# A change to a kernel

A Trainium2 kernel in raw Bass for eight cores. Each change is traced through the code before it is run; then its result is given, and at the end why.

## The inputs

From the reference program:

~~~python
kernel_name = 'mk_vit_tower_d1_tok_img256_r4_ca8fe8'
~~~

The reference program's inputs, by name, type and shape, before any split over the cores:

~~~text
x: float32 [16, 1, 224, 224]
L0_tok_W: float32 [64, 64]
L0_tok_b: float32 [64]
L0_attn_Wk: float32 [64, 64]
L0_attn_Wq: float32 [64, 64]
L0_attn_Wv: float32 [64, 64]
L0_attn_Wlr: float32 [64, 1]
L0_attn_blr: float32 [1]
L0_attn_Ws: float32 [2, 64, 64]
L0_attn_bs: float32 [2, 64]
L0_ffn_ln1_w: float32 [64]
L0_ffn_ln2_w: float32 [64]
L0_ffn_wq: float32 [64, 64]
L0_ffn_wk: float32 [32, 64]
L0_ffn_wv: float32 [32, 64]
L0_ffn_wo: float32 [64, 64]
L0_ffn_router_w: float32 [8, 64]
L0_ffn_w1: float32 [8, 170, 64]
L0_ffn_w2: float32 [8, 64, 170]
L0_ffn_w3: float32 [8, 170, 64]
~~~

## The kernel

This version passes the check below. Parts that the changes do not touch are left out, as marked.

~~~python
from contextlib import ExitStack
import numpy as np
import concourse.bass as bass
from concourse import mybir
F32 = mybir.dt.float32
F32R = mybir.dt.float32r
BF16 = mybir.dt.bfloat16
ALU = mybir.AluOpType
ACT = mybir.ActivationFunctionType
AX = mybir.AxisListType
IMAGES = 16
CORES = 8
OWN = IMAGES // CORES
SIDE = 28
TOK = SIDE * SIDE
TP = 112
NT = TOK // TP
D = 64
PATCH = 8
NH, NKV, HD = 4, 2, 16
# ... lines 21 to 26 left out
PAIR_W = 2 * MAIN + TAIL_W
CHUNKS = [(0, 4), (4, 7)]
HALF = IMAGES * TOK // 2
WIDE = 512
GROUP_W = [WIDE] * (HALF // WIDE) + [HALF % WIDE]
GROUPS = len(GROUP_W)
GROUP_AT = [sum(GROUP_W[:g]) for g in range(GROUPS)]
CHUNK = 128
BANK = 512
def key_chunks(qt):
    keys, n = (qt + 1) * TP, -(-(qt + 1) * TP // BANK)
    return [(k * keys // n, (k + 1) * keys // n) for k in range(n)]
FILLS = sum(len(key_chunks(qt)) for qt in range(NT)) * NH
# ... lines 40 to 54 stand in the diff
C_FOLD = C_DEN + 128
C_LOW64 = C_FOLD + 64
C_LOW32 = C_LOW64 + 1
C_MAXROW = C_LOW32 + 1
C_RANK = C_MAXROW + NH
C_ALL = C_RANK + NT * NE
F_TOK, F_KV, F_W1, F_W1T, F_KT, F_COLS = 0, D, 3 * D, 4 * D, 5 * D, 7 * D
F_BTOK, F_B0, F_B1, F_BLR, F_WLR = range(F_COLS, F_COLS + 5)
F_ALL = F_COLS + 5
# ... lines 64 to 70 stand in the diff
            src = (out * 2 + r // 64) * HD + d
            low = part % 2 if out < 2 else part // 2
            c[src, (C_SELL if low else C_SELH) + out * 128 + r] = 1
    for p in range(PAIRS):
        for r in range(128):
            e = 2 * p + r // 64
            c[e, C_PAIR + p * 128 + r] = 1
            c[32 + e, C_PAIR + p * 128 + r] = 1
    for r in range(128):
        c[32 * (r // 32) + HD, C_DEN + r] = 1
    c[:, C_FOLD:C_FOLD + 64] = np.concatenate([np.eye(64), np.eye(64)])
# ... lines 82 to 85 left out
    c[:, C_RANK:C_RANK + NT * NE] = np.tile(np.arange(NE, 0, -1), NT)
# ... lines 87 to 92 left out
    inv = 1.0 / 10000.0 ** (np.arange(0, HD, 2, dtype=np.float32) / HD)
    freqs = np.outer(np.arange(TOK, dtype=np.float32), inv)
    emb = np.concatenate([freqs, freqs], -1)
    sign = np.where(np.arange(HD) < HD // 2, -1, 1).astype(np.float32)
    cos = np.tile(np.cos(emb).T, (NH + NKV, 1))
    sin = np.tile((np.sin(emb) * sign).T, (NH + NKV, 1))
    return c, np.stack([cos, sin], 1).astype(np.float32)
# ... lines 100 to 106 left out
        ins.then_inc(self.sem, 1)
        self.eng.wait_ge(self.sem, self.base + self.n)
def vit_block(nc, A):
    ctx = ExitStack()
    with ctx:
        def sb(name, shape, dt=F32):
            return ctx.enter_context(nc.sbuf_tensor(name, shape, dt))
        def sem(name):
            return ctx.enter_context(nc.semaphore(name))
        con = sb("con", [128, C_ALL])
# ... lines 117 to 124 stand in the diff
        nws = sb("nws", [128, 2, D + 1])
        wq_pair = sb("wq_pair", [128, 128])
        centre = sb("centre", [128, D])
        ln_bias = sb("ln_bias", [128, 2])
        NV = NKV * HD
        NA = 2 * QK
        NB = NE
        araw = sb("araw", [128, NA + NV])
        attnw = sb("attnw", [128, NA + NV])
        rraw = sb("rraw", [128, NB])
# ... lines 135 to 153 left out
        rows = [TP, NT, D]
        st = each("st", [TP, 8, NT])
        st2 = sb("st2", [TP, 8, NT])
        kx = each("kx", [Q_ROWS, NKV, TOK], F32R)
# ... lines 158 to 166 left out
        wide = lambda name: first(name, [128, WIDE])
# ... lines 168 to 176 left out
        hsq, logv, rs1 = [[wide(f"{n}_{k}") for k in range(2)] for n in ("hsq", "logv", "rs1")]
        error, dz2f, dsum, dz1f = [wide(n) for n in ("error", "dz2f", "dsum", "dz1f")]
        si2, t2, si2m, u2 = [wide(n) for n in ("si2", "t2", "si2m", "u2")]
        alr_rows = first("alr_rows", [128, 2 * HALF // CHUNK])
        si1, u1 = [[wide(f"{n}_{k}") for k in range(2)] for n in ("si1", "u1")]
        t1, si1m = wide("t1"), wide("si1m")
# ... lines 183 to 185 left out
        own_mid = [first(f"own_mid{i}", rows) for i in range(OWN)]
        own_sq = [first(f"own_sq{i}", rows) for i in range(OWN)]
        first_room.close()
        h2, x2 = each("h2", rows), each("x2", rows)
        qx = each("qx", [Q_ROWS, NH, TOK], F32R)
        pv = each("pv", [128, TOK])
        yn = sb("yn", [128, TOK])
        sq2 = sb("sq2", rows)
# ... lines 194 to 214 left out
        zz = sb("zz", [128, 2, 448])
        zacc = sb("zacc", [128, TOK])
        P = ctx.enter_context(nc.psum_tensor("P", [128, 8, BANK], F32))
        B_DZ, B_Z1, B_KMV, B_Z2, B_DA, B_XS = 0, 2, 3, 4, 5, 6
        GRAD_AT = BANK // 2
        flat = P[:, :, :].rearrange("p b n -> p (b n)")
# ... lines 221 to 227 left out
        def in_turn(order, **stages):
            for name in order:
                next(stages[name], None)
            for stage in stages.values():
# ... lines 232 to 235 left out
        def second_pass(recall, memory, prepare, residual, maxima, shift, scores, after, route, spread, experts, finish):
            in_turn(ATTENTION_TURN, o=recall(), m=memory(), p=prepare(0), q=prepare(1), d=residual(), x=maxima(0), u=shift(0),
# ... lines 238 to 240 left out
        signals = {
            "loaded": "each of FIRST_LOADS has landed",
            "own_in": "the patch weights and this core's own patches have landed",
            **{f"patch_in{k}": f"sync: part {k} of all images' patches has landed" for k in range(PATCH_LOADS)},
            "later_loaded": "each of LATER_LOADS has landed",
            "pool_set": "Pool: one memset done (Pool's own order)",
            "first_set": "Pool: the memsets that the first stage reads are done",
            "set_done": "Pool: the remaining memsets are done",
            "dve_steps": "DVE: one step of a chain of dependent DVE instructions done",
            "bias_ps": "PE: mean of the patch bias",
            "fold_w_ps": "PE: both layers' weights folded with the key projection",
# ... lines 252 to 258 stand in the diff
            "hsq_ready": "ACT: their squares",
            "var_ps": "PE: variance of each token, on every feature's row",
            "log_ready": "ACT: ln(variance + eps)",
            "rs1_ready": "ACT: 1 / standard deviation",
            "x1f_ready": "DVE: normalised tokens, over the group's patches",
            "own_ps": "PE: own image's tokens, token-major",
            "own_saved": "ACT: the same in SBUF",
            "own_var": "DVE: their variance",
            "own_rstd": "Pool: their 1 / standard deviation",
            "own_ready": "DVE: own image's normalised tokens",
# ... lines 269 to 271 left out
            "early_ps": "PE: the tokens' part of layer 2's pre-activation (odd counts), of the error (even counts)",
            "kmv_ps": "PE: keys - values + silu of layer 1",
# ... lines 274 to 280 left out
            "dsum_ready": "DVE: the same with the skip path's part",
            "slope1": "DVE: layer 1's slope",
            "grad_added": "DVE: group g's part of the weight gradients, added in SBUF",
            "dz1_ready": "DVE: layer 1's gradient, feature-major",
            "xs_turned": "PE: tokens (odd counts), silu of layer 1 (even counts) turned to rows",
            "xs_saved": "ACT: those rows in SBUF",
            "alr_ready": "ACT: tanh of the learning-rate logits",
            "dz_turned": "PE: a layer's gradient turned to rows",
            "dz_saved": "DVE: those rows times the learning rate",
# ... lines 290 to 292 left out
            "nws_ready": "DVE: updated weights and biases",
# ... lines 294 to 299 left out
            "attnw_ready": "ACT: the attention's weights times its norm's",
# ... lines 301 to 314 left out
            "h2_saved": "DVE: an image's part of it in SBUF",
            "rest_ps": "PE: a chunk of the normalised tokens, token-major",
            "rest_saved": "ACT: an image's part of it in SBUF",
            "qx_zero": "Pool: rows below the queries zeroed",
            "smax_ps": "PE: one block of masked scores",
            "smax_read": "DVE: its row maximum",
            "max_ready": "DVE: all row maxima of an image",
            "mxt_ps": "PE: a chunk's maxima as rows",
            "mrow_act": "ACT: one head's maxima row, chunk 0",
            "mrow_dve": "DVE: one head's maxima row, chunk 1",
            "st_ps": "PE: two heads' shifted scores, keys on partitions",
            "exp_done": "ACT: their exponentials",
            "diag_done": "Pool: future keys of a diagonal block zeroed",
            "pv_ps": "PE: a piece's weighted values and sums",
            "pv_saved": "ACT: a chunk of them in SBUF",
            "den_ps": "PE: each head's sum on all its rows",
# ... lines 331 to 342 left out
            "xmh_ready": "ACT: its high part",
# ... lines 344 to 347 left out
            "wt_ready": "DVE: the experts' weights by token",
            "wt_ps": "PE: the same turned to rows",
            "wth_ready": "ACT: their high part",
# ... lines 351 to 355 left out
            "bw_ps": "PE: a pair's routing weights on its rows",
            "bw_saved": "ACT: the same in SBUF",
            "y_ps": "PE: w2 products of a pair",
            "z_ready": "DVE: w2 products times routing weights",
            "z_added": "Pool: pairs summed so far (4 a chunk)",
            "fold_ps": "PE: both experts of each pair summed, token rows",
# ... lines 362 to 364 left out
        S = {name: sem(name) for name in signals}
        in_prepare = {
            "qk_ps": "PE: queries and keys of a chunk, then values",
            "rope_read": "DVE: a chunk's two products with cos and sin",
            "rope_done": "DVE: their sum",
            "qkh_ready": "ACT: its high part",
            "qkl_ready": "DVE: its low part",
            "v_saved": "ACT: the values in SBUF",
            "spread0_ps": "PE: chunk 0 of two heads' rows",
            "spread1_ps": "PE: chunk 1 of two heads' rows",
            "rows0_ready": "chunk 0 of those rows in SBUF",
# ... lines 376 to 383 stand in the diff
            return 4 * i + (0 if c else 2)
        def spread_bank(i, o):
            return 4 * i + (2 if o == 1 else 0)
        OWN_FROM = 4
        OWN_BANK = [4 + (OWN_FROM + 2 + i) % 4 for i in range(OWN)]
        SHIFT_BANK = 6
        SPREAD_BANK = [4, 0]
        XT_BANK = B_DZ
        H_BANK = [B_Z2, B_KMV]
        QUERY_BANK = [B_Z1, 1]
# ... lines 394 to 397 left out
        def spread_rows(eng, copy, i, o, c):
            dst, first, b = kx[i] if o == 2 else qx[i], 0 if o == 2 else 2 * o, spread_bank(i, o) + c
            eng.wait_ge(SP[i][f"spread{c}_ps"], o + 1)
            copy(dst[0:64, first, tok_cols(c)], P[0:64, b, 0:width(c)])
            copy(dst[0:64, first + 1, tok_cols(c)],
                 P[64:128, b, 0:width(c)]).then_inc(SP[i][f"rows{c}_ready"], 1)
# ... lines 404 to 406 left out
        for k in range(2 * PAIRS):
            part = slice(k * PAIR_W, (k + 1) * PAIR_W)
            SPLIT.append((mraw[:, part], wmh[:, part], wml[:, part], 1))
        FIRST_LOADS = ((fraw[:], A["fw"]), (con[:, 0:C_FIRST], A["con"][:, 0:C_FIRST]), (ws[:], A["ws"]))
        LATER_LOADS = ((con[:, C_FIRST:], A["con"][:, C_FIRST:]), (rope[:], A["rope"]), (wq_pair[:], A["wq"]),
# ... lines 412 to 433 left out
        def _(pool):
# ... lines 435 to 438 left out
            for i in range(OWN):
                settings += [(v1[i][:], 0.0), (mx[i][:], 0.0), (kx[i][64:, :, :].bitcast(F32), 1.0),
# ... lines 441 to 448 left out
            half = con[0:TP, C_HALF:C_HALF + NT]
# ... lines 450 to 457 left out
            def recall():
                pool.wait_ge(S["nws_ready"], 1)
                for k in range(OWN):
                    nc.gpsimd.memset(qx[k][64:, :, :].bitcast(F32), 0.0).then_inc(S["qx_zero"], 1)
# ... lines 462 to 466 left out
            def residual():
                pool.wait_ge(S["qx_zero"], OWN)
                pool.wait_ge(SP[1]["qkl_ready"], 2)
# ... lines 470 to 472 left out
                    pool.wait_ge(S["xrs_ready"], 2 + c + 1)
                    if c:
                        pool.wait_ge(S["xln_ready"], c)
                    nc.gpsimd.tensor_tensor(xln[:, cols], xc[:, cols], rs_ln[:, cols], ALU.mult).then_inc(S["xln_ready"], 1)
                pool.wait_ge(S["xln_ready"], 2)
                yield
            def maxima(i):
                yield
            def shift(i):
# ... lines 482 to 487 stand in the diff
                        for hp in range(2):
                            pool.wait_ge(S["exp_done"], i * 22 + 2 * n + hp + 1)
                            d = pt[0:TP, (11 * i + n) % 2, 2 * hp:2 * hp + 2, kb * TP:(kb + 1) * TP]
                            nc.gpsimd.affine_select(out=d, in_=d, compare_op=ALU.is_ge, fill=0.0, base=0,
                                                    pattern=[[0, 2], [1, TP]], channel_multiplier=-1
                                                    ).then_inc(S["diag_done"], 1)
                    yield
            def after(i):
                for k in range(2):
# ... lines 497 to 505 left out
            def experts(j):
                for n in range(27):
                    if n % 3 == 2 and n > 2:
# ... lines 509 to 518 left out
                        before = zz[:, 0, 0:w] if p == 1 else zacc[:, cols]
                        ins = nc.gpsimd.tensor_tensor(zacc[:, cols], before, zz[:, g % 2, 0:w], ALU.add)
# ... lines 521 to 525 left out
        def _(pe):
            mm = nc.tensor.matmul
            def transposes(src, rows, b, ready):
                for c, (t0, t1) in enumerate(CHUNKS):
                    for t in range(t0, t1):
                        last = nc.tensor.transpose(P[0:rows, b + c, (t - t0) * TP:(t - t0 + 1) * TP],
# ... lines 532 to 535 left out
            mm(P[:, 4, 0:1], con[:, C_MEAN:C_MEAN + 128], fraw[:, F_BTOK:F_BTOK + 1],
               start=True, stop=True).then_inc(S["bias_ps"], 1)
            for l in range(2):
                last = mm(P[:, 5, l * D:(l + 1) * D], fraw[0:D, F_KT:F_KT + 2 * D], ws[0:D, l, 0:D], start=True, stop=True)
            last.then_inc(S["fold_w_ps"], 1)
            mm(P[0:D, 6, 0:D], con[0:D, C_LESS0:C_LESS0 + D], fraw[0:D, F_KV:F_KV + D],
               start=True, stop=True).then_inc(S["less0_ps"], 1)
            def tiled(b, lhs, rhs, ready):
                for t in range(NT):
                    last = mm(P[0:TP, b, t * D:(t + 1) * D], lhs(t), rhs, start=True, stop=True)
# ... lines 546 to 551 left out
            def same_half(bank, weights, moving, g, first, last):
                for r in halves:
                    ins = mm(P[r, bank, 0:GROUP_W[g]], weights(r), moving[r, :], start=first, stop=last)
                return ins
            def other_half(bank, weights, moving, g, first, last):
                for k, r in enumerate(halves):
                    ins = mm(P[halves[1 - k], bank, 0:GROUP_W[g]], weights[r, :], moving[r, :], start=first, stop=last)
# ... lines 559 to 566 left out
            def variances(g):
# ... lines 568 to 572 left out
                same_half(4 + g % 4, lambda r: con[r, C_MEAN + r.start:C_MEAN + r.stop], hsq[g % 2][:, 0:GROUP_W[g]], g, True,
# ... lines 574 to 584 left out
            def to_rows(src, g, banks, at, weights, turned_back):
                for j in range(GROUP_W[g] // CHUNK):
                    for k, r in enumerate(halves):
                        for c in halves:
                            tok = slice(j * CHUNK + c.start, j * CHUNK + c.stop)
                            last = mm(P[c, banks[k], at + j * D:at + (j + 1) * D], src[r, tok], weights(r),
                                      start=True, stop=True)
                last.then_inc(S[turned_back], 1)
            def gradient(g):
# ... lines 594 to 596 left out
                for t in range(n):
                    for c in halves:
                        for k, r in enumerate(halves):
                            last = mm(P[c, B_DZ + 1 - k, GRAD_AT:GRAD_AT + 2 * D], xs_rows[g % 2][r, t, c],
# ... lines 601 to 664 left out
            mm(P[:, B_DA, 0:D], wk_less0[0:D, :], gsum[0:D, 0:D], start=True, stop=True)
            mm(P[:, B_DA + 1, 0:D], wk_less0[:], gsum[:, D:2 * D], start=True, stop=True)
            for l in range(2):
                for half in range(2):
                    last = mm(P[half * D:(half + 1) * D, BIAS_BANK, l:l + 1], gsum[0:1, l * D:(l + 1) * D], ident[0:1, 0:1],
# ... lines 670 to 672 left out
            def by_image(bank, weights, moving, c, first=True, last=True):
                for r in halves:
                    ins = mm(P[r, bank, 0:width(c)], weights(r), moving[r, tok_cols(c)], start=first, stop=last)
# ... lines 676 to 689 left out
            def memory():
# ... lines 691 to 693 left out
                for c, (t0, t1) in enumerate(CHUNKS):
# ... lines 695 to 699 left out
                    by_image(VAR_BANK + c, lambda r: con[r, C_MEAN + r.start:C_MEAN + r.stop], xsq, c).then_inc(S["xvar_ps"], 1)
                yield
                pe.wait_ge(S["attnw_ready"], 1)
                for c in range(2):
# ... lines 704 to 709 left out
                    for k in range(2):
                        for i, r in enumerate(halves):
                            last = mm(P[0:QK, qk_bank(i, c) + k, 0:width(c)], attnw[r, k * QK:(k + 1) * QK],
                                      xa[r, tok_cols(c)], start=True, stop=True)
                            if k:
                                last.then_inc(SP[i]["qk_ps"], 1)
# ... lines 716 to 718 left out
            def prepare(i):
                b = 4 * i
                S = SP[i]
# ... lines 722 to 726 left out
                for t in range(NT):
                    last = mm(P[0:TP, b + 2, t * NV:(t + 1) * NV], xa[halves[i], t * TP:(t + 1) * TP], attnw[halves[i], NA:NA + NV],
# ... lines 729 to 734 left out
                for o in range(3):
                    for c in range(2):
# ... lines 737 to 741 left out
                        if o == 2:
                            pe.wait_ge(S[f"rows{c}_ready"], 1)
                        bank = spread_bank(i, o) + c
                        mm(P[:, bank, 0:width(c)], sel[0:QK, o, :], qkh[i][:, tok_cols(c)], start=True, stop=False)
                        mm(P[:, bank, 0:width(c)], sel[0:QK, 3 + o, :], qkl[i][:, tok_cols(c)], start=False,
                           stop=True).then_inc(S[f"spread{c}_ps"], 1)
                    yield
            def residual():
                for c, (t0, t1) in enumerate(CHUNKS):
                    pe.wait_ge(SP[1][f"rows{c}_ready"], 2)
                    pe.wait_ge(S["xln_ready"], c + 1)
                    for t in range(t0, t1):
                        last = nc.tensor.transpose(P[0:TP, REST_BANK + c, (t - t0) * 128:(t - t0 + 1) * 128],
                                                   xln[:, t * TP:(t + 1) * TP], ident)
                    last.then_inc(S["rest_ps"], 1)
# ... lines 757 to 785 stand in the diff
            def shift(i):
                for c, (t0, t1) in enumerate(CHUNKS):
                    if c == 0:
                        pe.wait_ge(S["smax_read"], FILLS * i + EARLY_FILLS)
                    else:
                        pe.wait_ge(S["max_ready"], i + 1)
                    if i:
                        pe.wait_ge(S["pv_saved"], c + 1)
                    else:
                        pe.wait_ge(S["rest_saved"], 2 * OWN)
                    for t in range(t0, t1):
                        last = mm(P[64:96, SHIFT_BANK + c, (t - t0) * TP:(t - t0 + 1) * TP], mx[i][:, t, :],
                                  ident[0:TP, 0:TP], start=True, stop=True)
# ... lines 799 to 819 stand in the diff
                    if q0 == kb * TP:
                        pe.wait_ge(S["diag_done"], 14 * i + 2 * kb + 2)
                    c = n >= EARLY_PIECES
                    for h in range(NH):
# ... lines 824 to 837 stand in the diff
                    pe.wait_ge(S["smax_read"], FILLS * OWN)
                pe.wait_ge(S["pv_saved"], 2 * i + 2)
                for c in range(2):
                    mm(P[:, DEN_BANK[i] + c, 0:width(c)], con[:, C_DEN:C_DEN + 128], pv[i][:, tok_cols(c)], start=True,
                       stop=True).then_inc(S["den_ps"], 1)
                yield
                pe.wait_ge(S["yn_ready"], 2 * i + 2)
                if i:
                    pe.wait_ge(S["wts_ready"], 2)
                tiled(b, lambda t: yn[:, t * TP:(t + 1) * TP], wo[:], S["wo_ps"])
                yield
            def route(i):
# ... lines 850 to 854 left out
                for t in range(NT):
                    last = mm(P[0:TP, b, t * 2 * NE:(t + 1) * 2 * NE], xm[i][:, t * TP:(t + 1) * TP], wr[:],
# ... lines 857 to 863 left out
            def experts(j):
                def up(n):
                    c, p, k = n // 12, n // 3 % 4, n % 3
                    m = TAIL_W if k == 2 else MAIN
                    for b, ready, freed in ((2, "h1_ps", "silu_done"), (4, "h3_ps", "hh_ready")):
                        if n >= 2:
                            pe.wait_ge(S[freed], 24 * j + n - 1)
                        elif n == 0 and b == 2 and not j:
                            pe.wait_ge(S["exp_done"], 22 * OWN)
                        if n == 0 and b == 2:
                            pe.wait_ge(S["xm_ready"], 2 * j + 2)
                        elif n == 0 and b == 4:
# ... lines 876 to 881 left out
                        for w in (wmh, wml):
                            last = mm(P[0:m, b + n % 2, 0:width(c)], w[:, o:o + m], xm[j][:, tok_cols(c)],
                                      start=(w is wmh), stop=(w is wml))
                        last.then_inc(S[ready], 1)
                def down(g):
# ... lines 887 to 893 left out
                    mm(P[:, 7, 0:w], selp[:, p, :], wts[j][:, tok_cols(c)], start=True,
# ... lines 895 to 898 left out
                    elif not j:
                        pe.wait_ge(S["den_log"], 2 * OWN)
                    for e in range(2):
                        mm(P[64 * e:64 * e + 64, 6, 0:w], w2[:, 3 * p + e, :], hh[:, g % 2, e, 0:w], start=True,
                           stop=False)
                    for e in range(2):
                        last = mm(P[64 * e:64 * e + 64, 6, 0:w], w2[64 * e:64 * e + TAIL, 3 * p + 2, :],
# ... lines 906 to 913 left out
            def finish(j):
                for c, (t0, t1) in enumerate(CHUNKS):
# ... lines 916 to 921 left out
                    for t in range(t0, t1):
                        last = mm(fold_out(end, c, t - t0), zacc[:, t * TP:(t + 1) * TP],
                                  con[:, C_FOLD:C_FOLD + 64], start=True, stop=not end)
                    if end:
                        pe.wait_ge(S["z_ready"], 8 * OWN)
                        for t in range(t1 - t0):
                            last = mm(fold_out(end, c, t), zz[:, 1, t * TP:(t + 1) * TP],
                                      con[:, C_FOLD:C_FOLD + 64], start=False, stop=True)
# ... lines 930 to 933 left out
        def _(act):
            copy = lambda out, in_: nc.scalar.activation(out, in_, ACT.Copy)
            def evacuate(dst, rows, b, ps, ready, i, per, n, S=S):
                for c in range(2):
                    act.wait_ge(S[ps], i * per + n + c)
                    copy(dst[0:rows, tok_cols(c)], P[0:rows, b + c, 0:width(c)]).then_inc(S[ready], 1)
# ... lines 940 to 947 left out
            def rows_saved(dst, first, at, w, n, skip=0):
                act.wait_ge(S["xs_turned"], n)
                m = w // CHUNK
                rows = dst[:, 0:2 * m, first + skip:first + D].rearrange("p (h j) f -> p h j f", h=2)
                copy(rows, row_tiles(at, w)[:, :, :, skip:]).then_inc(S["xs_saved"], 1)
# ... lines 953 to 1046 left out
            def prepare(i):
                if i:
                    yield
                for c in range(2):
                    act.wait_ge(SP[i]["rope_done"], c + 1)
                    copy(qkh[i][:, tok_cols(c)], qk[i][:, tok_cols(c)]).then_inc(SP[i]["qkh_ready"], 1)
# ... lines 1053 to 1056 left out
                act.wait_ge(SP[i]["qk_ps"], 3)
                copy(v1[i][:, :, :, 0:HD], P[0:TP, 4 * i + 2, 0:NT * NV].rearrange("p (t g d) -> p t g d", g=NKV, d=HD)
                     ).then_inc(SP[i]["v_saved"], 1)
# ... lines 1060 to 1073 left out
            def shift(i):
                act.wait_ge(S["mxt_ps"], 2 * i + 1)
                for h in range(NH):
                    nc.scalar.activation(qx[i][64:96, h, tok_cols(0)], P[64:96, SHIFT_BANK, 0:width(0)], ACT.Copy,
                                         scale=con[64:96, C_MAXROW + h:C_MAXROW + h + 1]
                                         ).then_inc(S["mrow_act"], 1)
                yield
                yield
            def scores(i):
                def saved(c, pieces):
                    act.wait_ge(S["pv_ps"], 11 * i + pieces)
# ... lines 1085 to 1092 stand in the diff
                        m = 22 * i + 2 * n + hp
                        act.wait_ge(S["st_ps"], m + 1)
                        b = (m % 2) * 2
# ... lines 1096 to 1104 stand in the diff
                    cols = tok_cols(c)
                    act.wait_ge(S["den_ps"], 2 * i + c + 1)
                    nc.scalar.activation(yn[:, cols], P[:, DEN_BANK[i] + c, 0:width(c)], ACT.Ln).then_inc(S["den_log"], 1)
                    act.wait_ge(S["den_log"], 2 * i + c + 1)
                    nc.scalar.activation(yn[:, cols], yn[:, cols], ACT.Exp, scale=-1.0).then_inc(S["rden_ready"], 1)
                yield
            def route(i):
                if i:
                    act.wait_ge(S["wts_ready"], 2 * i)
                evacuate(xmh, 128, AFTER_BANK[i], "xd2_ps", "xmh_ready", i, 2, 1)
# ... lines 1115 to 1143 left out
        def _(dve):
# ... lines 1145 to 1149 left out
            def variance(src, centre, var, link, st, sq, xc=None):
                if centre:
                    link(V.reduce_sum(st[:, 0, :], src, axis=AX.X))
                    link(V.scalar_tensor_tensor(xc, over_tiles(st[:, 0, :]), -1.0 / D, src, ALU.mult, ALU.add))
                    src = xc
                link(V.tensor_tensor(sq, src, src, ALU.mult))
                link(V.reduce_sum(st[:, 5, :], sq, axis=AX.X))
                V.tensor_scalar(st[:, 2, :], st[:, 5, :], 1.0 / D, EPS_LN if centre else EPS_RMS, ALU.mult,
                                ALU.add).then_inc(var, 1)
            dve.wait_ge(S["loaded"], 16 * len(FIRST_LOADS))
            dve.wait_ge(S["first_set"], 1)
            link(V.reduce_sum(fmean[:], fraw[:, F_TOK:F_TOK + D], axis=AX.X))
            link(V.tensor_scalar(fmean[:], fmean[:], -1.0 / D, None, ALU.mult))
            V.tensor_scalar(w_tok, fraw[:, F_TOK:F_TOK + D], fmean[:], None, ALU.add)
# ... lines 1164 to 1172 left out
            for n, r in enumerate(halves):
                V.tensor_copy(w_turn[r, 1:], con[r, C_ID + n * D + 1:C_ID + (n + 1) * D])
# ... lines 1175 to 1178 left out
            for half in range(2):
                V.tensor_copy(wk_less0[D:2 * D, half * D:(half + 1) * D], con[D:2 * D, C_ID + D:C_ID + 2 * D])
            for r in halves:
                V.tensor_tensor(centre[r, :], ident[r, r], con[r, C_MEAN + r.start:C_MEAN + r.stop], ALU.subtract)
# ... lines 1183 to 1187 left out
            for g in range(GROUPS):
                if g in OWN_AT:
                    i = OWN_AT.index(g)
                    dve.wait_ge(S["own_saved"], i + 1)
                    variance(h_of[i], True, S["own_var"], link, st[i], own_sq[i][:], own_mid[i][:])
                dve.wait_ge(S["rs1_ready"], g + 1)
                V.scalar_tensor_tensor(x1f[:, cols_of(g)], P[:, g % 4, 0:GROUP_W[g]], bias_tok[:],
                                       rs1[g % 2][:, 0:GROUP_W[g]], ALU.add, ALU.mult).then_inc(S["x1f_ready"], 1)
            for i in range(OWN):
                dve.wait_ge(S["own_rstd"], i + 1)
                V.tensor_tensor(x1_of[i], own_mid[i][:], over_tiles(st[i][:, 3, :]), ALU.mult).then_inc(S["own_ready"], 1)
            dve.wait_ge(S["later_loaded"], 16 * len(LATER_LOADS))
# ... lines 1200 to 1207 stand in the diff
                V.tensor_tensor(dsum[:, 0:w], P[:, B_DA, 0:w], error[:, 0:w], ALU.add).then_inc(S["dsum_ready"], 1)
                dve.wait_ge(S["slope1"], g + 1)
                dve.wait_ge(S["dsum_ready"], g + 1)
                V.scalar_tensor_tensor(dz1f[:, 0:w], u1[g % 2][:, 0:w], -2.0, dsum[:, 0:w], ALU.add,
                                       ALU.mult).then_inc(S["dz1_ready"], 1)
            def slope1(g):
                w, k = GROUP_W[g], g % 2
                dve.wait_ge(S["curve1"], 3 * g + 3)
                V.scalar_tensor_tensor(u1[k][:, 0:w], t1[:, 0:w], -1.0, si1m[:, 0:w], ALU.add,
                                       ALU.mult).then_inc(S["slope1"], 1)
            def add_gradient(g):
                dve.wait_ge(S["grad_ps"], g + 1)
                src = P[:, B_DZ:B_DZ + 2, GRAD_AT:GRAD_AT + 2 * D]
                if g:
                    dve.wait_ge(S["grad_added"], g)
                    ins = V.tensor_tensor(gparts[:], gparts[:], src, ALU.add)
# ... lines 1224 to 1226 left out
            def weighted_rows(g, first, n):
# ... lines 1228 to 1236 left out
                V.scalar_tensor_tensor(dst, rates, 1.0, src, ALU.add, ALU.mult).then_inc(S["dz_saved"], 1)
            for g in range(GROUPS):
# ... lines 1239 to 1248 left out
                V.tensor_tensor(error[:, 0:w], P[:, B_KMV, 0:w], si2[:, 0:w], ALU.add).then_inc(S["kmv_used"], 1)
                dve.wait_ge(S["curve2"], 3 * g + 3)
                V.scalar_tensor_tensor(u2[:, 0:w], t2[:, 0:w], -1.0, si2m[:, 0:w], ALU.add,
# ... lines 1252 to 1254 left out
                V.scalar_tensor_tensor(dz2f[:, 0:w], u2[:, 0:w], -2.0, error[:, 0:w], ALU.add,
# ... lines 1256 to 1270 left out
            V.tensor_tensor(gsum[:], gparts[:, 0, :], gparts[:, 1, :], ALU.add).then_inc(S["gsum_ready"], 1)
# ... lines 1272 to 1275 left out
            link(V.tensor_scalar(gtmp[:], gtmp[:], EPS_ADAM, None, ALU.add))
# ... lines 1277 to 1284 left out
            def low_parts(dst, high, low, b, given, ready, i, S=S):
                r = dst.shape[0]
                for c in range(2):
                    dve.wait_ge(S[given], 2 * i + c + 1)
                    V.scalar_tensor_tensor(dst[:, tok_cols(c)], high[:, tok_cols(c)].bitcast(F32),
                                           con[0:r, low:low + 1], P[0:r, b + c, 0:width(c)], ALU.mult,
                                           ALU.add).then_inc(S[ready], 1)
            post = Steps(dve, S["post_steps"])
            router = Steps(dve, S["route_steps"])
            def recall():
                for c in range(2):
# ... lines 1296 to 1298 left out
                    V.tensor_tensor(recall_1[:, cols], silu_1[:, cols], queries[:, cols], ALU.add).then_inc(S["a1_ready"], 1)
                dve.wait_ge(S["h_saved"], 2)
                for c in range(2):
                    cols = tok_cols(c)
                    dve.wait_ge(S["a1_ready"], c + 1)
                    V.tensor_tensor(with_1[:, cols], recall_1[:, cols], h_own[:, cols], ALU.add).then_inc(S["with_1"], 1)
                for c in range(2):
# ... lines 1306 to 1308 left out
                    V.tensor_tensor(recall_2[:, cols], with_1[:, cols], silu_2[:, cols], ALU.add).then_inc(S["recalled"], 1)
# ... lines 1310 to 1322 left out
            def prepare(i):
                for c in range(2):
                    cols, b = tok_cols(c), qk_bank(i, c)
                    dve.wait_ge(SP[i]["qk_ps"], c + 1)
                    V.tensor_tensor(qk[i][:, cols], P[0:QK, b, 0:width(c)], rope[:, 0, cols], ALU.mult)
                    V.tensor_tensor(qk_sin[i][:, cols], P[0:QK, b + 1, 0:width(c)], rope[:, 1, cols],
                                    ALU.mult).then_inc(SP[i]["rope_read"], 1)
                    dve.wait_ge(SP[i]["rope_read"], c + 1)
                    V.tensor_tensor(qk[i][:, cols], qk[i][:, cols], qk_sin[i][:, cols], ALU.add).then_inc(SP[i]["rope_done"], 1)
                    yield
                for c in range(2):
                    cols = tok_cols(c)
                    dve.wait_ge(SP[i]["qkh_ready"], c + 1)
                    V.tensor_tensor(qkl[i][:, cols], qk[i][:, cols], qkh[i][:, cols].bitcast(F32),
                                    ALU.subtract).then_inc(SP[i]["qkl_ready"], 1)
                yield
                for o in range(3):
                    if not i:
                        spread_rows(dve, V.tensor_copy, i, o, 1)
                    yield
            def residual():
                yield
            def maxima(i):
                f = 0
                for qt in range(NT):
# ... lines 1348 to 1356 stand in the diff
                V.tensor_tensor(mx[i][:, 4:NT, 0:NH], mx[i][:, 4:NT, 0:NH], mx2[i][:],
                                ALU.max).then_inc(S["max_ready"], 1)
                yield
            def scores(i):
                yield
            def shift(i):
                yield
                dve.wait_ge(S["mxt_ps"], 2 * i + 2)
                for h in range(NH):
                    V.tensor_scalar(qx[i][64:96, h, tok_cols(1)], P[64:96, SHIFT_BANK + 1, 0:width(1)],
                                    con[64:96, C_MAXROW + h:C_MAXROW + h + 1], None,
                                    ALU.mult).then_inc(S["mrow_dve"], 1)
                yield
            rank = con[0:TP, C_RANK:C_RANK + NT * NE].rearrange("p (t e) -> p t e", e=NE)
            def after(i):
# ... lines 1372 to 1381 left out
                V.tensor_tensor(x2[i][:], x2[i][:], tiles(b), ALU.add).then_inc(S["wo_used"], 1)
# ... lines 1383 to 1385 left out
                V.tensor_tensor(h2[i][:], h2[i][:], x2[i][:], ALU.add).then_inc(S["rest_ready"], 1)
# ... lines 1387 to 1391 left out
            def route(i):
# ... lines 1393 to 1399 left out
                link(V.tensor_tensor(rs(2), rs(2), lg[:, :, 1, :], ALU.add))
                link(V.reduce_max(st2[:, 0, :], rs(2), axis=AX.X))
# ... lines 1402 to 1404 left out
                link(V.reduce_sum(st2[:, 1, :], rs(1), axis=AX.X))
# ... lines 1406 to 1409 left out
                for k in range(2):
                    link(V.reduce_max(st2[:, 4 + k, :], src, axis=AX.X))
# ... lines 1412 to 1414 left out
                    link(V.reduce_max(st2[:, 6, :], rs(3), axis=AX.X))
                    link(V.tensor_tensor(rs(4 + k), rank, over_tiles(st2[:, 6, :], NE), ALU.is_equal))
                    if k == 0:
                        link(V.scalar_tensor_tensor(rs(2), rs(4), -2.0, rs(1), ALU.mult, ALU.add))
                        src = rs(2)
                    yield
                link(V.tensor_tensor(rs(5), rs(5), rs(4), ALU.add))
                link(V.tensor_tensor(rs(1), rs(1), rs(5), ALU.mult))
                link(V.reduce_sum(st2[:, 6, :], rs(1), axis=AX.X))
                yield
                link(V.tensor_scalar(st2[:, 6, :], st2[:, 6, :], EPS_TOP, None, ALU.add))
# ... lines 1426 to 1433 left out
            def experts(j):
                for n in range(27):
# ... lines 1436 to 1446 left out
                    if n % 3 == 2 and n > 2:
# ... lines 1448 to 1453 left out
                        V.tensor_tensor(zz[:, g % 2, 0:w], bw[:, g % 2, 0:w], P[:, 6, 0:w],
                                        ALU.mult).then_inc(S["z_ready"], 1)
                    yield
            def finish(j):
                for c, (t0, t1) in enumerate(CHUNKS):
                    dve.wait_ge(S["rest_ready"], j + 1)
                    dve.wait_ge(S["fold_ps"], 2 * j + c + 1)
                    folded = P[0:TP, 2:2 + t1 - t0, 0:D] if (j, c) == LAST_GROUP[:2] else P[0:TP, c, 0:(t1 - t0) * D].rearrange("p (t f) -> p t f", f=D)
                    V.tensor_tensor(x2[j][:, t0:t1, :], h2[j][:, t0:t1, :], folded, ALU.add).then_inc(S["out_ready"], 1)
                    yield
            second_pass(recall, memory, prepare, residual, maxima, shift, scores, after, route, spread, experts, finish)
# ... lines 1465 to 1473 stand in the diff
    first, end = LOAD_FROM[k], LOAD_FROM[k + 1]
    return GROUP_AT[first], GROUP_AT[end - 1] + GROUP_W[end - 1]
def cols_of(g):
    return slice(GROUP_AT[g], GROUP_AT[g] + GROUP_W[g])
PIECES = [(kb, kb * TP, 448) for kb in range(4)] + [(kb, max(448, kb * TP), TOK) for kb in range(NT)]
EARLY_PIECES = 4
EARLY_FILLS = 4 * NH
LAST_GROUP = (OWN - 1, len(CHUNKS) - 1, PAIRS - 1)
def lay_out(x, L0_tok_W, L0_tok_b, L0_attn_Wk, L0_attn_Wq, L0_attn_Wv, L0_attn_Wlr, L0_attn_blr, L0_attn_Ws,
# ... lines 1483 to 1486 left out
    halves = np.concatenate([patches[:, :HALF], patches[:, HALF:]], 0)
    twice = lambda a: np.concatenate([a, a], 0)
    col = lambda a: a.reshape(1, -1)
    zero = lambda *s: np.zeros(s, np.float32)
    same = lambda a: a.reshape(-1, 1)
    fw = np.concatenate([twice(L0_tok_W.T), twice(L0_attn_Wk), twice(L0_attn_Wv), twice(L0_attn_Ws[1]),
                         twice(L0_attn_Ws[1].T), twice(L0_attn_Wk.T), twice(L0_attn_Wk.T), twice(same(L0_tok_b)),
                         twice(same(L0_attn_bs[0])), twice(same(L0_attn_bs[1])),
                         np.repeat(L0_attn_blr.reshape(1, 1), 2 * D, 0), twice(L0_attn_Wlr)], 1)
    half = HD // 2
    swap = (np.arange(QK) // HD) * HD + (np.arange(QK) % HD + half) % HD
    wqk = np.concatenate([L0_ffn_wq, L0_ffn_wk], 0)
    attnw = np.concatenate([wqk, wqk[swap], L0_ffn_wv], 0).T
# ... lines 1500 to 1504 left out
    w13 = np.concatenate(pairs, 0).T
# ... lines 1506 to 1514 left out
    con, rope = shape_constants()
    out = {
        "con": con, "rope": rope, "patches": halves, "own": patches, "fw": fw,
        "tokw": np.concatenate([L0_tok_W.T, col(L0_tok_b), zero(D - 1, D)], 0),
        "ws": np.concatenate([twice(L0_attn_Ws.transpose(1, 0, 2)), twice(L0_attn_bs.T)[:, :, None]], 2),
        "wq": np.concatenate([np.concatenate([L0_attn_Wq, zero(D, D)], 1), np.concatenate([zero(D, D), L0_attn_Wq], 1)], 0),
        "attnw": attnw, "router": L0_ffn_router_w.T, "lnw": np.stack([L0_ffn_ln1_w, L0_ffn_ln2_w], 1),
        "w13": w13, "w2": w2, "wo": wo,
    }
    return {k: np.ascontiguousarray(v) for k, v in out.items()}
def kernel(**inputs):
    import concourse.bacc as bacc
    from concourse.bass_utils import run_bass_kernel_spmd
    arrays = lay_out(**{k: np.asarray(v) for k, v in inputs.items()})
# ... lines 1529 to 1535 left out
    maps = [{**{f"in_{k}": v for k, v in arrays.items()}, "in_own": np.ascontiguousarray(own[:, c])}
            for c in range(CORES)]
    r = run_bass_kernel_spmd(nc, maps, core_ids=list(range(CORES)))
    return np.concatenate([r.results[c]["out_tokens"].reshape(OWN, TOK, D) for c in range(CORES)], 0)
~~~

## The check

Each version is built for the chip and then run in the instruction-level simulator with its race detector on. The run must end, and the outputs must be finite and agree with the reference within bounds. A version can fail by a data race, a semaphore race, a deadlock, NaN or inf, wrong values, a read of memory that it has not written, or a refusal by the build. The simulator fills memory that was never written with NaN and refuses most reads of bytes that still belong to an earlier tile.

## Change 1, to the kernel above

~~~diff
--- before.py
+++ after.py
@@ -40,15 +40,16 @@
 LEAST = 256
 LR, WD, MAX_ALR, EPS_ADAM = 0.001, 0.01, 0.1, 1e-8
 EPS_LN, EPS_RMS, EPS_TOP = 1e-5, 1e-6, 1e-9
-NEG = -1e30
+NEG, LOWEST = -1e30, -3e38
 Q_ROWS = 128
+STRIP = 448
 C_ID = 0
 C_MEAN = C_ID + 128
 C_LESS0 = C_MEAN + 128
 C_HALF = C_LESS0 + D
 C_FIRST = C_HALF + NT
 C_MASK = C_FIRST
-C_SELH = C_MASK + TP
+C_SELH = C_MASK + STRIP
 C_SELL = C_SELH + 3 * 128
 C_PAIR = C_SELL + 3 * 128
 C_DEN = C_PAIR + PAIRS * 128
@@ -64,7 +65,7 @@
 def shape_constants():
     c = np.zeros((128, C_ALL), np.float32)
     c[:, C_ID:C_ID + 128] = np.eye(128)
-    c[:TP, C_MASK:C_MASK + TP] = np.triu(np.full((TP, TP), NEG), 1)
+    c[:TP, C_SELH - TP:C_SELH] = np.triu(np.full((TP, TP), NEG), 1)
     for out in range(3):
         for r in range(128):
             part, d = (r % 64) // 16, r % 16
@@ -117,8 +118,7 @@
         rope = sb("rope", [QK, 2, TOK])
         sel = sb("sel", [128, 6, 128], F32R)
         selp = sb("selp", [40, PAIRS, 128], F32R)
-        idb = sb("idb", [TP, TP], BF16)
-        maskb = sb("maskb", [TP, TP], BF16)
+        masked = sb("masked", [TP, 2, STRIP])
         ident = con[:, C_ID:C_ID + 128]
         tokw = sb("tokw", [128, D])
         ws = sb("ws", [128, 2, D + 1])
@@ -252,7 +252,6 @@
             "less0_ps": "PE: Wk with feature 0's row taken off the others",
             "centre_ready": "DVE: centred patch weights and bias",
             "fw_ready": "DVE: the folded first-pass weights",
-            "masks_ready": "DVE: selection, identity and causal mask copies",
             "high_parts": "ACT: high part of weight block n (SPLIT)",
             "weights_split": "DVE: low part of weight block n (SPLIT)",
             "hc_ps": "PE: centred tokens of group g",
@@ -376,8 +375,7 @@
             "rows1_ready": "chunk 1 of those rows in SBUF",
         }
         SP = [{name: sem(f"{name}_{i}") for name in in_prepare} for i in range(OWN)]
-        def fill_bank(i, f):
-            return f % 4 if not i and f < EARLY_FILLS else 4 + f % 2
+        RING = [[0, 1, 2, 3], [4, 5]]
         AFTER_BANK = [4, 0]
         DEN_BANK = [4, 6]
         def qk_bank(i, c):
@@ -482,6 +480,7 @@
                 yield
             def scores(i):
                 for n, (kb, q0, q1) in enumerate(PIECES):
+                    yield
                     if n:
                         yield
                     if q0 == kb * TP:
@@ -757,29 +756,21 @@
                 yield
             def maxima(i):
                 pe.wait_ge(S["qx_zero"], OWN)
-                pe.wait_ge(S["masks_ready"], 1)
+                if i:
+                    for c in range(2):
+                        pe.wait_ge(SP[1][f"rows{c}_ready"], 3)
                 pe.wait_ge(SP[i]["rows0_ready"], 3)
                 pe.wait_ge(SP[i]["rows1_ready"], 3)
-                f = 0
+                ring, f = RING[i], 0
                 for qt in range(NT):
                     for h in range(NH):
                         for k0, k1 in key_chunks(qt):
-                            if not i and f < EARLY_FILLS:
-                                if f >= 4:
-                                    pe.wait_ge(S["smax_read"], f - 3)
-                            elif not i and f < EARLY_FILLS + 2:
-                                for c in range(2):
-                                    pe.wait_ge(SP[1][f"rows{c}_ready"], 3)
-                            else:
-                                pe.wait_ge(S["smax_read"], FILLS * i + f - 1)
+                            if f >= len(ring):
+                                pe.wait_ge(S["smax_read"], FILLS * i + f + 1 - len(ring))
                             wide = max(k1 - k0, LEAST)
-                            diag = max(k0, qt * TP)
-                            o = fill_bank(i, f) * BANK - k0
-                            last = mm(flat[0:TP, o + k0:o + k0 + wide], qx[i][:, h, qt * TP:(qt + 1) * TP],
-                                      kx[i][:, h // 2, k0:k0 + wide], start=True, stop=diag >= k1)
-                            if diag < k1:
-                                last = mm(flat[0:TP, o + diag:o + k1], idb[:],
-                                          maskb[:, diag - qt * TP:k1 - qt * TP], start=False, stop=True)
+                            o = ring[f % len(ring)] * BANK
+                            last = mm(flat[0:TP, o:o + wide], qx[i][:, h, qt * TP:(qt + 1) * TP],
+                                      kx[i][:, h // 2, k0:k0 + wide], start=True, stop=True)
                             last.then_inc(S["smax_ps"], 1)
                             f += 1
                             yield
@@ -799,21 +790,22 @@
                     last.then_inc(S["mxt_ps"], 1)
                     yield
             def scores(i):
-                def weights(n):
+                def weights(n, hp):
                     kb, q0, q1 = PIECES[n]
-                    for hp in range(2):
-                        m = 22 * i + 2 * n + hp
-                        if n == 0:
-                            pe.wait_ge(S["mrow_act"], 4 * i + 2 * hp + 2)
-                        if n == EARLY_PIECES:
-                            pe.wait_ge(S["mrow_dve"], 4 * i + 2 * hp + 2)
-                        if m >= 2:
-                            pe.wait_ge(S["exp_done"], m - 1)
-                        for j in range(2):
-                            first_q = min(q0, q1 - LEAST)
-                            last = mm(P[0:TP, (m % 2) * 2 + j, 0:q1 - first_q], kx[i][:, hp, kb * TP:(kb + 1) * TP],
-                                      qx[i][:, 2 * hp + j, first_q:q1], start=True, stop=True)
-                        last.then_inc(S["st_ps"], 1)
+                    m = 22 * i + 2 * n + hp
+                    if n == 0:
+                        pe.wait_ge(S["mrow_act"], 4 * i + 2 * hp + 2)
+                    if n == EARLY_PIECES:
+                        pe.wait_ge(S["mrow_dve"], 4 * i + 2 * hp + 2)
+                    if m >= 2:
+                        pe.wait_ge(S["exp_done"], m - 1)
+                    else:
+                        pe.wait_ge(S["smax_read"], FILLS)
+                    for j in range(2):
+                        first_q = min(q0, q1 - LEAST)
+                        last = mm(P[0:TP, (m % 2) * 2 + j, 0:q1 - first_q], kx[i][:, hp, kb * TP:(kb + 1) * TP],
+                                  qx[i][:, 2 * hp + j, first_q:q1], start=True, stop=True)
+                    last.then_inc(S["st_ps"], 1)
                 def values(n):
                     kb, q0, q1 = PIECES[n]
                     pe.wait_ge(S["exp_done"], 22 * i + 2 * n + 2)
@@ -824,14 +816,14 @@
                         last = mm(P[32 * h:32 * h + 32, 6 + c, q0 - 448 * c:q1 - 448 * c], v1[i][:, kb, h // 2, :],
                                   pt[0:TP, (11 * i + n) % 2, h, q0:q1], start=(kb == 0), stop=(kb == (6 if c else 3)))
                     last.then_inc(S["pv_ps"], 1)
-                weights(0)
-                yield
-                for n in range(1, len(PIECES) + 1):
+                for n in range(len(PIECES) + 1):
                     if n < len(PIECES):
-                        weights(n)
-                    yield
-                    values(n - 1)
-                    yield
+                        for hp in range(2):
+                            weights(n, hp)
+                            yield
+                    if n:
+                        values(n - 1)
+                        yield
             def after(i):
                 b = AFTER_BANK[i]
                 if not i:
@@ -1085,8 +1077,6 @@
                     copy(pv[i][:, tok_cols(c)], P[:, 6 + c, 0:width(c)]).then_inc(S["pv_saved"], 1)
                 for n, (kb, q0, q1) in enumerate(PIECES):
                     unread = max(0, q0 - (q1 - LEAST))
-                    if n:
-                        yield
                     if 11 * i + n >= 2:
                         act.wait_ge(S["pv_ps"], 11 * i + n - 1)
                     for hp in range(2):
@@ -1096,9 +1086,11 @@
                         nc.scalar.activation(pt[0:TP, (11 * i + n) % 2, 2 * hp:2 * hp + 2, q0:q1],
                                              P[0:TP, b:b + 2, unread:unread + q1 - q0], ACT.Exp,
                                              scale=float(HD) ** -0.5).then_inc(S["exp_done"], 1)
+                        yield
                     if n == EARLY_PIECES + 1:
                         saved(0, EARLY_PIECES)
-                    yield
+                    if n:
+                        yield
                 saved(1, len(PIECES))
             def after(i):
                 for c in range(2):
@@ -1200,8 +1192,6 @@
             dve.wait_ge(S["set_done"], 1)
             V.tensor_copy(sel[:], con[:, C_SELH:C_SELH + 768].rearrange("p (o r) -> p o r", o=6))
             V.tensor_copy(selp[:], con[0:40, C_PAIR:C_PAIR + PAIRS * 128].rearrange("p (o r) -> p o r", o=PAIRS))
-            V.tensor_copy(idb[:], con[0:TP, C_ID:C_ID + TP])
-            V.tensor_copy(maskb[:], con[0:TP, C_MASK:C_MASK + TP]).then_inc(S["masks_ready"], 1)
             def before_first(g):
                 w = GROUP_W[g]
                 dve.wait_ge(S["da_ps"], g + 1)
@@ -1348,9 +1338,16 @@
                     for h in range(NH):
                         for k0, k1 in key_chunks(qt):
                             dve.wait_ge(S["smax_ps"], FILLS * i + f + 1)
-                            o = fill_bank(i, f) * BANK
+                            o = RING[i][f % len(RING[i])] * BANK
                             part = mx2[i][:, qt - 4, h:h + 1] if k0 else mx[i][:, qt, h:h + 1]
-                            V.reduce_max(part, flat[0:TP, o:o + k1 - k0], axis=AX.X).then_inc(S["smax_read"], 1)
+                            if k1 == (qt + 1) * TP:
+                                if FILLS * i + f >= 2:
+                                    dve.wait_ge(S["smax_read"], FILLS * i + f - 1)
+                                V.tensor_tensor_reduce(masked[:, f % 2, 0:k1 - k0], flat[0:TP, o:o + k1 - k0],
+                                                       con[0:TP, C_SELH - (k1 - k0):C_SELH], 1.0, LOWEST, ALU.add, ALU.max,
+                                                       accum_out=part).then_inc(S["smax_read"], 1)
+                            else:
+                                V.reduce_max(part, flat[0:TP, o:o + k1 - k0], axis=AX.X).then_inc(S["smax_read"], 1)
                             f += 1
                             yield
                 dve.wait_ge(S["smax_read"], FILLS * i + FILLS)
@@ -1465,9 +1462,9 @@
 LOAD_FROM = [0, 1, 3, 6, 9, GROUPS]
 PATCH_LOADS = len(LOAD_FROM) - 1
 OWN_AT = (7, 10)
-ATTENTION_TURN = ("omm" + "ppppqppq" + "xxxxq" * 3 + "xxxqxdu" + "xxxxx" + "sxxx" * 6 + "sxxu" +
-                  "yyyy" + "sysysys" * 4 + "t" + "yyyyy" + "zyyy" * 6 + "zyyt" +
-                  "za" + "zza" * 2 + "za" + "zzr" * 2 + "zr" * 5 + "rrr" + "zzw")
+ATTENTION_TURN = ("omm" + "ppppqppq" + "xxxxq" * 4 + "xxd" + "x" * 8 + "u" + "x" * 15 +
+                  "sysyu" + "syysysy" * 7 + "t" + "syysysy" + "sysysy" + "sysysys" + "zyzt" +
+                  "zz" + "za" + "zzzza" * 2 + "zza" + "zzzzr" * 2 + "zzr" * 5 + "rrrw")
 EXPERT_TURN = "ae" + "eea" * 3 + "eeer" * 2 + "er" * 7 + "eev"
 EXPERT_TURN2 = "eeefef" + "e" * 15 + "g"
 def load_columns(k):
~~~

### Trace

1. Hunks in order.
 - Constants: `LOWEST`, `STRIP = 448`. The mask region of `con` widens from 112 to 448 columns, and later offsets shift.
 - `shape_constants`: the triangle goes to the last 112 strip columns.
 - SBUF: `idb` and `maskb` go, `masked` [112, 2, 448] fp32 comes. `masks_ready` goes.
 - `fill_bank` becomes `RING` (image 0: banks 0-3; image 1: banks 4, 5).
 - Pool `scores`: one more `yield` per piece.
 - PE `maxima`: new waits and ring, no mask matmul. PE `scores`: split by head pair.
 - ACT `scores`: yields moved.
 - DVE: mask copies go, and diagonal chunks use `tensor_tensor_reduce`.
 - `ATTENTION_TURN` is rewritten.

2. Does the strip align with every diagonal chunk? `key_chunks`: qt 0 to 3 give one chunk of 112, 224, 336, 448. qt=4 gives (0,280),(280,560), qt=5 halves of 336, qt=6 halves of 392. Fills: (4 + 6)·4 = 40. The condition `k1 == (qt + 1) * TP` picks the last chunk. `con[0:TP, C_SELH - (k1 - k0):C_SELH]` has at most 448 columns and ends in the triangle, whose column 0 is key qt·112. For qt=4 that is 168 zeros, then 112 triangle columns: keys 448 to 559. First chunks hold only past keys. Rows are queries, and `triu(...,1)` marks later keys. The values agree.

3. Who writes the strip before it is read? `c` starts as zeros, `C_MASK = C_FIRST`, so it arrives with `con[:, C_FIRST:]`. DVE passes the `later_loaded` wait before the second pass. `con`, the numpy array and later offsets all use the same names.

4. Operands of the new instruction: in0 is fp32 PSUM, in1 SBUF at partition 0, output SBUF, accumulator `mx` or `mx2`. Only one tensor comes from PSUM and only one from SBUF, so neither the second-PSUM-input rule nor the two-quadrant hang in the Trainium skill's Vector engine page applies. -1e30 plus a score and -3e38 are finite fp32. The positional order 1.0, `LOWEST`, add, max reads as scale, start, op0, op1. The Trainium skill does not give that signature.

5. Can two writes to `masked` overlap unordered? With F = 40i+f, slot f%2 was last used by fill F-2 at the latest, and 40 is even, so parity carries over between images. `wait_ge(S["smax_read"], F - 1)` says fills 0 to F-2 are complete. At F=2 it waits for 1; at F=40 for 39. It covers each reuse. The fills write `mx`/`mx2` columns once each, and the final max waits for all 40.

6. PE ring. Image 0, f=4, bank 0: wait 40·0+4+1-4 = 1, so fill 0 was read. f=39: wait 36, fill 35 was read. Image 1, f=2, bank 4: wait 41, the first fill of image 1. f=39: wait 78. DVE reads `RING[i][f % len]` in the same bank. The widest write is max(448,256) ≤ 512. At qt=0 it writes 256 and reads 112. A single matmul with start and stop now closes each group.

7. What held those banks before? Banks 0-3: image 0's spreads, o=0 and 2 in 0,1 and o=1 in 2,3. The waits for `rows0_ready`, `rows1_ready` at 3 close them. Banks 4, 5: image 1's o=2 spread, closed by the new `SP[1]` waits at 3. During image 0's fills 16 to 39 the others are image 1's preparation (4-7) and shift (6,7). The definition of `REST_BANK` is left out, but its predecessor waits and `rest_saved` fit bank 6. None visibly touches 0-3.

8. Scores banks 0-3 against image 0's fills: m=0 and m=1 take the `else` and wait `smax_read` ≥ 40. m=2 waits `exp_done` 1; m=22 waits 21, exactly the exponential that read the same pair at m=20. Banks 4,5 for `DEN_BANK[0]` wait `FILLS * OWN` = 80.

9. Turn counts. x: 16+2+8+15 = 41; DVE `maxima` needs 40 fills plus one for `max_ready`. q before d: 2+4 = 6, as many as before. s: 2+21+3+3+4 = 33. y: 2+28+4+3+3+1 = 41. z: 2+2+1+8+2+8+10 = 33. a=4, r=10, as before.

10. Do the three score streams line up? PE: n=0 has calls 1,2; n≥1 has weights, weights, values(n-1); call 33 gives values(10). ACT: exp(0,0), exp(0,1), then exp, exp, idle per n; call 33 gives `saved(1, 11)`. Pool: diagonal 0 on call 2, diagonal 1 on call 5. ACT at n=2 (call 6) waits `pv_ps` 1, issued by PE in call 5. PE values(1) at call 8 waits the diagonal issued at Pool call 5. ACT `saved(0,4)` at call 17 waits values(3), PE call 14. No wait points forward.

11. Shifts. First u at x=26: PE waits `smax_read` 16, already issued. ACT then rewrites rows 64-96 of `qx[0]`, columns 0-447: do later fills read them? Fills from 16 on use qt≥4, columns 448 up. No. The second u comes after x=41 and waits `max_ready` 1. First t at s=23, y=30: needs `pv_saved` 1 (issued at s=17) and 56 reads. The second t follows s=33 and y=41; `pv_saved` 2 and `max_ready` 2 are both issued. The intervening z calls are weights(0,·), needing only `mrow_act`.

12. Bank 7 at piece 4: weights(4,1) waits `mrow_dve` 4i+4 before any values(4), so DVE has finished reading the shift bank. `pt` reuse waits `pv_ps` 11i+n-1; for i=1, n=0 that is 10, values(9), same buffer parity (11 and 9). It holds.

13. Removed `masks_ready`: did it guard `sel` or `selp` too? PE spreads read `sel` before the old wait in queue order, behind `qkh_ready`, which follows `rope_done` from later DVE work. VectorE is strict FIFO in the Trainium skill's PSUM page, and the chain into PE remains for `selp`, read later still. No printed wait on the name is left.

14. Space: `con` +1344, `masked` +3584, old pair -448: +4480 bytes a partition. The total cannot be formed from the printed lines, so a refusal for space stays possible.

15. Weighing: no fault is found in printed lines. The riskiest access is the fill of banks 0-3 past fill 16 beside the first scores, closed by `pe.wait_ge(S["smax_read"], FILLS)`. Second is `masked` reuse, closed by the F-1 wait. Space and the positional arguments are the leftover doubts. The forecast is a pass.

Verdict before the run: it passes the check (chance of passing: 86 in 100).

### Result

The version passed the check. It also gave the right result on a Trainium2 chip.

## Why change 1 passed

A near version deadlocked:

~~~text
DeadlockException: Deadlock detected!
simulate(): machine quiescent with 22 timeline(s) still parked — deadlock:
  core 0 I-165: parked on SemWait { wait: SyncWait { sync_type: semaphore, id: 187, ant_name: Some("exp_done"), wait_mode: sem_ge_imm, wait_value: Some(23), wait_reg: None }, receive_overhead_ns: 35 }
  core 0 I-2317: parked on SemWait { wait: SyncWait { sync_type: semaphore, id: 184, ant_name: Some("mrow_act"), wait_mode: sem_ge_imm, wait_value: Some(6), wait_reg: None }, receive_overhead_ns: 12 }
[cut]
~~~

From that version to this one:

~~~diff
--- before.py
+++ after.py
@@ -1464,5 +1464,5 @@
 OWN_AT = (7, 10)
 ATTENTION_TURN = ("omm" + "ppppqppq" + "xxxxq" * 4 + "xxd" + "x" * 8 + "u" + "x" * 15 +
-                  "sysyu" + "syysysy" * 8 + "sysys" + "ysysys" + "y" * 5 + "zyzt" +
+                  "sysyu" + "syysysy" * 7 + "t" + "syysysy" + "sysysy" + "sysysys" + "zyzt" +
                   "zz" + "za" + "zzzza" * 2 + "zza" + "zzzzr" * 2 + "zzr" * 5 + "rrrw")
 EXPERT_TURN = "ae" + "eea" * 3 + "eeer" * 2 + "er" * 7 + "eev"
~~~

The easiest place to break is the order of image 1's shift against image 1's scores. PE's first `z` call is `weights(0, 0)`, which waits `pe.wait_ge(S["mrow_act"], 4 * i + 2 * hp + 2)`, that is 6 for i=1. ACT supplies counts 5 to 8 only in its first `t` call, after `mxt_ps` reaches 3, and PE issues that count in its own first `t` call. So a `t` must come before the first `z`. The passing order has one, in `"syysysy" * 7 + "t"`, after 23 `s` and 30 `y` calls. By then `pv_saved` 1 (ACT call 17) and the 56 reads that PE waits for are already issued.

The near version has no `t` before `"zyzt"`. PE parks on `mrow_act` 6, which the message names, with the `mxt_ps` instruction that would release it behind it on the same queue. The parked `exp_done` 23 is Pool's `i * 22 + 2 * n + hp + 1` for i=1, n=0, and follows from the missing scores.

The near order also gives 32 `s` calls against the 33 needed, which leaves `values(10)` and ACT's `saved(1, len(PIECES))` to the later drain. That may be a second cycle; the parked PE hides it. The deciding rule comes from the code and the message: a queue cannot pass its own wait.

The trace in hindsight. The forecast was right. Step 11 decided it, with step 9's counts: first `t` at s=23, y=30, ahead of z calls that need `mrow_act`. It did not spell out the hazard that the near version meets, a first `z` before any `t`. Recounted, x=41, y=41, s=33, z=33, 40 fills an image and +4480 bytes all stand. One detail is false: step 11 says that the intervening z calls need only `mrow_act`, but for i=1 `weights(0, hp)` also waits `exp_done` 21 and 22 (m=22 and 23, of which step 8 gives the first). Both counts come from image 0's exponentials, which ACT issues within the 33 `s` calls, so the conclusion holds. Step 4 left the argument order of `tensor_tensor_reduce` open and step 14 the space total; the result settles both for this build. Step 7 on `REST_BANK` and step 13 on the guards of `sel` and `selp` leaned on left-out lines.

To carry over. When a turn string that fixes each engine's issue order is rewritten, check for every stage that the call producing a count precedes, on the producing queue, any wait that depends on it, and that each stage gets all its calls before a later stage needs its last result.
